# A change to a kernel

A Trainium2 kernel in Tile for eight cores. Each change is traced through the code before it is run; then its result is given, and at the end why.

## The inputs

From the reference program:

~~~python
kernel_name = 'mk_conv_preact_d1_conv_nchw64_f793cb'
~~~

The reference program's inputs, by name, type and shape, before any split over the cores:

~~~text
x: bfloat16 [8, 64, 224, 224]
L0_conv_W_id: bfloat16 [64, 64, 3, 3]
L0_conv_b_id: bfloat16 [64]
L0_conv_W_dl: bfloat16 [64, 64]
L0_conv_b_dl: bfloat16 [64]
L0_conv_W_al: bfloat16 [64, 64]
L0_conv_b_al: bfloat16 [64]
L0_conv_W1_low: bfloat16 [4, 64]
L0_conv_W2_low: bfloat16 [64, 4]
L0_conv_W_dh: bfloat16 [192, 192]
L0_conv_b_dh: bfloat16 [192]
L0_conv_W_ah: bfloat16 [192, 192]
L0_conv_b_ah: bfloat16 [192]
L0_conv_W1_high: bfloat16 [12, 192]
L0_conv_W2_high: bfloat16 [192, 12]
L0_conv_W_enc: bfloat16 [64, 256, 3, 3]
L0_conv_b_enc: bfloat16 [64]
~~~

## The kernel

This version passes the check below.

~~~python
import numpy as np
import ml_dtypes
import concourse.bass as bass
import concourse.tile as tile
from concourse import mybir
from concourse.libnrt import (
    PhysicalAddress,
    get_dma_mask_from_physical,
    logical_to_physical_core_id,
)
BF = mybir.dt.bfloat16
F32 = mybir.dt.float32
ALU = mybir.AluOpType
ACTF = mybir.ActivationFunctionType
AX = mybir.AxisListType
NC = 8
H = W = 224
C = 64
RS = H // NC
HALF = RS // 2
NK = HALF // 2
GN_N = 2 * H * W
EPS = 1e-5
DEC_LO = [-0.07576571478927333, -0.02963552764599851, 0.49761866763201545, 0.8037387518059161, 0.29785779560527736, -0.09921954357684722, -0.012603967262037833, 0.0322231006040427]
DEC_HI = [-0.0322231006040427, -0.012603967262037833, 0.09921954357684722, 0.29785779560527736, -0.8037387518059161, 0.49761866763201545, 0.02963552764599851, -0.07576571478927333]
MX = [0, 0, 6, 0, 0, 1, 1, 4, 5, 1, 3, 0, 0, 0, 3, 2]
MY = [0, 1, 0, 5, 2, 0, 2, 0, 0, 6, 0, 4, 6, 3, 5, 2]
def input_shard_spec():
    return {}
def _dilate(f, d):
    g = np.zeros((len(f) - 1) * d + 1)
    g[::d] = f
    return g
def _tables():
    base = np.convolve(_dilate(DEC_LO, 1), _dilate(DEC_LO, 2))
    gL = np.convolve(base, _dilate(DEC_LO, 4))
    gH = np.convolve(base, _dilate(DEC_HI, 4))
    n = H
    circ = {}
    for name, g in (("L", gL), ("H", gH)):
        m = np.zeros((n, n))
        for k, v in enumerate(g):
            m[np.arange(n), (np.arange(n) + k) % n] += v
        circ[name] = m
    def basis(u):
        b = np.cos(np.pi * u * (np.arange(n) + 0.5) / n) / np.sqrt(n)
        return b * np.sqrt(2.0) if u != 0 else b
    bs = np.stack([basis(u * 32) for u in range(7)], axis=1)
    proj = np.concatenate([circ["L"].T @ bs, circ["H"].T @ bs], axis=1)
    f = np.zeros((NC, 80, 2, 2, 74))
    for r in range(NC):
        for q in range(40):
            for par in range(2):
                rel = 2 * q + par if q < 39 else -2 + par
                for g in range(2):
                    dst = f[r, 40 * g + q, par, g]
                    for rho in range(30):
                        k = rel + 1 - rho
                        row = RS * r - 1 + rho
                        if 0 <= k < len(gL) and 0 <= row < H:
                            dst[2 * rho] = gL[k]
                            dst[2 * rho + 1] = gH[k]
                    if 0 <= rel < RS:
                        dst[60:74] = proj[RS * r + rel]
    ind = np.zeros((NC, 10, 4, W))
    for r in range(NC):
        for t, row in enumerate((RS * r, RS * r + 5, RS * r + 5, RS * r + RS - 1)):
            for dy in range(3):
                for dx in range(3):
                    for w in range(W):
                        ind[r, dy * 3 + dx, t, w] = 0 <= row + dy - 1 < H and 0 <= w + dx - 1 < W
            ind[r, 9, t, :] = 1
    hm = np.ones((NC, 128, 2))
    hm[0, :, 0] = 0
    hm[NC - 1, :, 1] = 0
    wf = np.zeros((112, 2, 462))
    for h in range(2):
        rows = slice(112 * h, 112 * h + 112)
        wf[:, h, 0:224] = circ["L"].T[rows]
        wf[:, h, 224:448] = circ["H"].T[rows]
        wf[:, h, 448:462] = proj[rows]
    psum = proj.sum(axis=0)
    d8 = (np.outer(psum, psum) / NC).reshape(2, 7, 2, 7).transpose(0, 2, 1, 3).reshape(196)
    dsum = np.array([bs[:, MX[g]].sum() * bs[:, MY[g]].sum() for g in range(16)])
    mask = np.zeros((49, 256))
    cf = np.zeros((128, 420))
    for o in range(256):
        g = o // 4 if o < 64 else (o - 64) // 12
        mask[MX[g] * 7 + MY[g], o] = 1
        if o < 64:
            cf[o, 384] = dsum[g]
        else:
            cf[(o - 64) % 96, 385 + (o - 64) // 96] = dsum[g]
    cf[:, 0:128] = np.kron(np.eye(64), np.ones((2, 2))) / GN_N
    for i in range(2):
        for c in range(64):
            for j in range(2):
                cf[i * 64 + c, 128 + 128 * i + j * 64 + c] = 1
    cf[:, 387] = 1.0
    gains = {"L": gL.sum(), "H": gH.sum()}
    for half, hh in enumerate("LH"):
        for kt, ww in enumerate("LH"):
            cf[64 * half : 64 * half + 64, 388 + kt] = -gains[hh] * gains[ww]
    for p in range(9):
        cf[p, 390 + p] = 1.0
    for p in range(128):
        cf[p, 400 + p % 2] = 1.0
        cf[p, 402 + p % 4] = 1.0
    cg = np.zeros((64, 452))
    cg[:, 0:196] = d8[None, :]
    cg[0:49, 196:452] = mask
    bf = ml_dtypes.bfloat16
    return dict(
        pf=f.reshape(NC, 80, 296).astype(bf),
        pi=ind.reshape(NC, 10, 896).astype(bf),
        hm=hm.astype(np.float32),
        wf=wf.reshape(112, 924).astype(bf),
        cf=cf.astype(np.float32),
        cg=cg.astype(np.float32),
        cb=np.eye(128).astype(bf),
    )
def kernel(tc, ins, outs):
    nc = tc.nc
    P = {k.replace("L0_conv_", ""): v for k, v in ins.items()}
    x = ins["x"]
    out = outs[0]
    T = _tables()
    dram = {k: nc.inline_tensor(v, name="tab_" + k) for k, v in T.items()}
    groups = [list(range(NC))]
    PE = nc.tensor
    V = nc.vector
    S = nc.scalar
    G = nc.gpsimd
    ET = mybir.EngineType
    from contextlib import ExitStack
    with ExitStack() as es:
        es.enter_context(tc.manual_schedule(engines={ET.PE, ET.Activation, ET.DVE, ET.SP}))
        cp = es.enter_context(tc.sbuf_pool(name="cp", bufs=1))
        pA = es.enter_context(tc.psum_pool(name="pA", bufs=2))
        pB = es.enter_context(tc.psum_pool(name="pB", bufs=2))
        pC = es.enter_context(tc.psum_pool(name="pC", bufs=2))
        pid = nc.sync.partition_id()
        X = [cp.tile([128, 30, W], BF, name=f"X{p}") for p in range(4)]
        S1 = cp.tile([112, 2, 74, 64], BF, name="S1")
        bands = cp.tile([128, 30, 2, W], BF, name="bands")
        E = cp.tile([128, NK, 448], BF, name="E")
        cfT = cp.tile([128, 420], F32, name="cfT")
        cgT = cp.tile([64, 452], F32, name="cgT")
        cbT = cp.tile([128, 128], BF, name="cbT")
        pfT = cp.tile([80, 296], BF, name="pfT")
        indT = cp.tile([128, 4, W], BF, name="indT")
        hmT = cp.tile([128, 2], F32, name="hmT")
        wfT = cp.tile([112, 924], BF, name="wfT")
        junk = cp.tile([128, 8, W], BF, name="junk")
        x0s = ExitStack()
        x0p = x0s.enter_context(tc.sbuf_pool(name="x0p", bufs=1))
        x0 = x0p.tile([80, 32, 2, W], BF, name="x0")
        WidN = x0p.tile([64, 576], BF, name="WidN")
        WencN = x0p.tile([64, 2304], BF, name="WencN")
        WalN = cp.tile([64, 64], BF, name="WalN")
        WahN = x0p.tile([96, 2, 192], BF, name="WahN")
        WdlN = cp.tile([64, 64], BF, name="WdlN")
        WdhN = x0p.tile([96, 2, 192], BF, name="WdhN")
        W1lN = cp.tile([4, 64], BF, name="W1lN")
        W1hN = cp.tile([12, 192], BF, name="W1hN")
        W2lN = cp.tile([64, 4], BF, name="W2lN")
        W2hN = cp.tile([96, 2, 12], BF, name="W2hN")
        bvec = cp.tile([128, 8], BF, name="bvec")
        Bt = cp.tile([128, 64], BF, name="Bt")
        wz = x0p.tile([128, 512], BF, name="wz")
        V.memset(wz[:], 0.0)
        V.memset(Bt[:], 0.0)
        V.memset(bvec[:], 0.0)
        V.memset(indT[:], 0.0)
        ident = cbT
        S.dma_start(out=cbT[:], in_=dram["cb"][:, :])
        S.dma_start(out=WdlN[:], in_=P["W_dl"][:, :])
        S.dma_start(out=WdhN[:], in_=P["W_dh"][:, :].rearrange("(k p) c -> p k c", k=2))
        S.dma_start(out=cfT[:], in_=dram["cf"][:, :])
        S.dma_start(out=cgT[:], in_=dram["cg"][:, :])
        xv = x[:, :, :, :].rearrange("b c (r q two) w -> b r q c two w", r=NC, two=2)
        xr = x[:, :, :, :].rearrange("b c (r h) w -> b c r h w", r=NC)
        nb1 = (pid + 1) % NC
        nb2 = (pid + 2) % NC
        nb7 = (pid + 7) % NC
        def load_rows(p, a, b):
            nc.sync.dma_start(
                out=X[p][:, 1 + a : 1 + b, :],
                in_=xr[2 * p : 2 * p + 2, :, bass.ds(pid, 1), a:b].rearrange("b c o h w -> (b c) (o h) w"),
            )
        def load_halo(p):
            nc.sync.dma_start(
                out=X[p][:, 0:1, :],
                in_=xr[2 * p : 2 * p + 2, :, bass.ds(nb7, 1), 27:28].rearrange("b c o h w -> (b c) (o h) w"),
            )
            nc.sync.dma_start(
                out=X[p][:, 29:30, :],
                in_=xr[2 * p : 2 * p + 2, :, bass.ds(nb1, 1), 0:1].rearrange("b c o h w -> (b c) (o h) w"),
            )
        def load_x0(blk, lo, n, q0, c0, c1):
            for g in range(2):
                nc.sync.dma_start(
                    out=x0[40 * g + lo : 40 * g + lo + n, c0:c1, :, :],
                    in_=xv[0, bass.ds(blk, 1), q0 : q0 + n, 32 * g + c0 : 32 * g + c1].rearrange("o q c t w -> (o q) c t w"),
                )
        load_rows(0, 0, 14)
        load_rows(0, 14, 28)
        nc.sync.dma_start(out=pfT[:], in_=dram["pf"][bass.ds(pid, 1), :, :].rearrange("o p e -> (o p) e"))
        load_x0(nb7, 39, 1, 13, 0, 32)
        for c0, c1 in ((0, 9), (9, 21), (21, 32)):
            load_x0(pid, 0, 14, 0, c0, c1)
            load_x0(nb1, 14, 14, 0, c0, c1)
            load_x0(nb2, 28, 11, 0, c0, c1)
        nc.sync.dma_start(out=wfT[:], in_=dram["wf"][:, :])
        nc.sync.dma_start(out=hmT[:], in_=dram["hm"][bass.ds(pid, 1), :, :].rearrange("o p e -> (o p) e"))
        load_halo(0)
        nc.sync.dma_start(out=WencN[:], in_=P["W_enc"][:, :, :, :].rearrange("o c a b -> o (c a b)"))
        nc.sync.dma_start(out=WidN[:], in_=P["W_id"][:, :, :, :].rearrange("o c a b -> o (c a b)"))
        nc.sync.dma_start(out=WalN[:], in_=P["W_al"][:, :])
        nc.sync.dma_start(out=WahN[:], in_=P["W_ah"][:, :].rearrange("(k p) c -> p k c", k=2))
        nc.sync.dma_start(out=indT[0:10], in_=dram["pi"][bass.ds(pid, 1), :, :].rearrange("o p (a b) -> (o p) a b", a=4))
        for p in range(1, 4):
            load_rows(p, 0, 14)
            load_rows(p, 14, 28)
            load_halo(p)
        G.dma_start(out=W1lN[:], in_=P["W1_low"][:, :])
        G.dma_start(out=W1hN[:], in_=P["W1_high"][:, :])
        G.dma_start(out=W2lN[:], in_=P["W2_low"][:, :])
        G.dma_start(out=W2hN[:], in_=P["W2_high"][:, :].rearrange("(k p) c -> p k c", k=2))
        col = lambda nm, a, b: P[nm][a:b].rearrange("(p one) -> p one", one=1)
        G.dma_start(out=bvec[0:64, 1:2], in_=col("b_dl", 0, 64))
        G.dma_start(out=bvec[0:96, 2:3], in_=col("b_dh", 0, 96))
        G.dma_start(out=bvec[0:96, 3:4], in_=col("b_dh", 96, 192))
        G.dma_start(out=bvec[0:64, 0:1], in_=col("b_id", 0, 64))
        G.dma_start(out=bvec[64:128, 0:1], in_=col("b_id", 0, 64))
        G.dma_start(out=bvec[0:64, 4:5], in_=col("b_al", 0, 64))
        G.dma_start(out=bvec[0:96, 5:6], in_=col("b_ah", 0, 96))
        G.dma_start(out=bvec[0:96, 6:7], in_=col("b_ah", 96, 192))
        G.dma_start(out=Bt[9:10, :], in_=P["b_enc"][:].rearrange("(one p) -> one p", one=1))
        Gm = cfT[:, 0:128]
        Rm = [cfT[:, 128:256], cfT[:, 256:384]]
        DCOL = cfT[0:96, 384:387]
        ONE = cfT[:, 387:388]
        NGAIN = cfT[:, 388:390]
        I9 = cfT[0:9, 390:399]
        SEL2 = cfT[:, 400:402]
        SEL4 = cfT[:, 402:406]
        D8 = cgT[:, 0:196]
        MASK = cgT[0:49, 196:452]
        def warm(n):
            for _ in range(n):
                ps = pA.tile([128, 512], F32, name="psWm", tag="a")
                PE.matmul(ps[:], wz[:, 0:128], wz[:], start=True, stop=True)
        W1T = cp.tile([96, 3, 12], BF, name="W1T")
        W2T = cp.tile([12, 3, 96], BF, name="W2T")
        WdT = cp.tile([64, 4, 192], BF, name="WdT")
        Wt = cp.tile([128, 9, 64], BF, name="Wt")
        WencT = x0p.tile([96, 3, 9, 64], BF, name="WencT")
        id2 = cp.tile([128, 64], BF, name="id2")
        bv = cp.tile([128, 8], F32, name="bv")
        bdD = cp.tile([96, 3], F32, name="bdD")
        V.memset(W1T[:], 0.0)
        V.memset(W2T[:], 0.0)
        V.memset(WencT[64:96, 0], 0.0)
        spl = ((0, 5), (5, 9))
        def id_transposes(s):
            t0, t1 = spl[s]
            ps = pA.tile([128, 8, 64], F32, name="psW", tag="a")
            for t in range(t0, t1):
                for hh in range(2):
                    PE.matmul(ps[64 * hh : 64 * hh + 64, t - t0, :], WidN[:, t::9], ident[0:64, 0:64], start=True, stop=True)
            V.tensor_copy(Wt[:, t0:t1], ps[:, 0 : t1 - t0, :])
        def enc_transposes(blk, s):
            k0, kn = ((0, 64), (64, 96), (160, 96))[blk]
            t0, t1 = spl[s]
            ps = pA.tile([128, 8, 64], F32, name="psE", tag="a")
            for t in range(t0, t1):
                PE.matmul(ps[0:kn, t - t0, :], WencN[:, k0 * 9 + t : (k0 + kn) * 9 : 9], ident[0:64, 0:64], start=True, stop=True)
            S.copy(WencT[0:kn, blk, t0:t1], ps[0:kn, 0 : t1 - t0, :])
        def wd_transposes():
            ps = pA.tile([128, 512], F32, name="psM", tag="a")
            PE.matmul(ps[0:64, 0:64], WdlN[:], ident[0:64, 0:64], start=True, stop=True)
            for k in range(2):
                PE.matmul(ps[0:64, 192 + 96 * k : 288 + 96 * k], WdhN[:, k, 0::3], ident[0:96, 0:96], start=True, stop=True)
            V.tensor_copy(WdT[:, 0, 0:64], ps[0:64, 0:64])
            V.tensor_copy(WdT[:, 1, :], ps[0:64, 192:384])
            ps = pA.tile([128, 512], F32, name="psM", tag="a")
            for b in range(1, 3):
                for k in range(2):
                    PE.matmul(ps[0:64, 192 * (b - 1) + 96 * k : 192 * (b - 1) + 96 * k + 96], WdhN[:, k, b::3], ident[0:96, 0:96], start=True, stop=True)
            V.tensor_copy(WdT[:, 2:4, :], ps[0:64, 0:384].rearrange("p (a b) -> p a b", a=2))
        def mlp_transposes():
            ps = pA.tile([128, 512], F32, name="psM", tag="a")
            PE.matmul(ps[0:64, 0:4], W1lN[:], ident[0:4, 0:4], start=True, stop=True)
            for k in range(2):
                PE.matmul(ps[0:96, 12 + 12 * k : 24 + 12 * k], W1hN[:, 96 * k : 96 * k + 96], ident[0:12, 0:12], start=True, stop=True)
            PE.matmul(ps[0:4, 64:128], W2lN[:], ident[0:64, 0:64], start=True, stop=True)
            for k in range(2):
                PE.matmul(ps[0:12, 128 + 96 * k : 224 + 96 * k], W2hN[:, k, :], ident[0:96, 0:96], start=True, stop=True)
            V.tensor_copy(W1T[0:64, 0, 0:4], ps[0:64, 0:4])
            V.tensor_copy(W1T[:, 1:3, :], ps[0:96, 12:36].rearrange("p (a b) -> p a b", a=2))
            V.tensor_copy(W2T[0:4, 0, 0:64], ps[0:4, 64:128])
            V.tensor_copy(W2T[:, 1:3, :], ps[0:12, 128:320].rearrange("p (a b) -> p a b", a=2))
        st = cp.tile([128, 4, 2], F32, name="st")
        sa = cp.tile([128, 4, 2], F32, name="sa")
        bn = cp.tile([128, 4, 14, 6], F32, name="bn")
        mv = cp.tile([128, 4, 3], F32, name="mv")
        def stat_v(p, q):
            V.bn_stats(bn[:, p, q], X[p][:, 1 + 2 * q : 3 + 2 * q, :].rearrange("p a b -> p (a b)"))
        def stat_a(p, na):
            src = X[p][:, 29 - na : 29, :]
            S.activation(junk[:, 0:na], src, ACTF.Square, accum_out=sa[:, p, 1:2])
            S.activation(junk[:, 0:na], src, ACTF.Identity, accum_out=sa[:, p, 0:1])
        def stat_end(p, na):
            nd = RS - na
            V.bn_aggr(mv[:, p, 0:2], bn[:, p, 0 : nd // 2])
            V.scalar_tensor_tensor(mv[:, p, 2:3], mv[:, p, 0:1], mv[:, p, 0:1], mv[:, p, 1:2], ALU.mult, ALU.add)
            if na:
                V.scalar_tensor_tensor(st[:, p, 0:1], mv[:, p, 0:1], float(nd * W), sa[:, p, 0:1], ALU.mult, ALU.add)
                V.scalar_tensor_tensor(st[:, p, 1:2], mv[:, p, 2:3], float(nd * W), sa[:, p, 1:2], ALU.mult, ALU.add)
            else:
                V.tensor_scalar(st[:, p, :], mv[:, p, 0:3:2], float(nd * W), None, ALU.mult)
        def allgather(dst, src):
            with tc.collective(replica_groups=groups, sems=1, shared_outs=[dst]) as cc:
                inc = cc.remote_dma_broadcast_einops(dst, src, remote_sem=cc.sems[0], repeat="R v e -> S (R v) e")
                cc.wait_inc(cc.sems[0], inc, acquire=[dst])
        def exchange(p0, n):
            nv = 2 * n
            ps = pC.tile([128, 512], F32, name="psX", tag="c")
            PE.matmul(ps[0:nv, 0:128], st[:, p0 : p0 + n, :].rearrange("p a b -> p (a b)"), Gm, start=True, stop=True)
            mine = cp.tile([nv, 128], F32, name=f"mine{p0}")
            V.tensor_copy(mine[:], ps[0:nv, 0:128])
            every = cp.tile([8 * nv, 128], F32, name=f"every{p0}")
            allgather(every[:], mine[:])
            return every
        mean = cp.tile([128, 5], F32, name="mean")
        rstd = cp.tile([128, 5], F32, name="rstd")
        sdv = cp.tile([128, 5], F32, name="sdv")
        shift = cp.tile([128, 5], F32, name="shift")
        cbias = cp.tile([128, 2, 4], F32, name="cbias")
        Wc = cp.tile([128, 4, 64], BF, name="Wc")
        edge = cp.tile([128, 4, 4], F32, name="edge")
        dummy = cp.tile([1, 1], F32, name="dummy")
        def affine(ps, cols, n, after=None):
            src = ps[:, 0 : 2 * n].rearrange("p (a b) -> p a b", b=2)
            sc = cp.tile([128, 2, n], F32, name=f"sc{cols.start}")
            dm = mean[:, cols]
            V.tensor_copy(dm, src[:, :, 0])
            V.tensor_tensor(sc[:, 0], dm, dm, ALU.mult)
            V.tensor_tensor(sc[:, 1], src[:, :, 1], sc[:, 0], ALU.subtract)
            V.tensor_scalar(sc[:, 1], sc[:, 1], 0.0, EPS, ALU.max, ALU.add)
            S.activation(sdv[:, cols], sc[:, 1], ACTF.Sqrt)
            if after:
                after()
            V.reciprocal(rstd[:, cols], sdv[:, cols])
            V.scalar_tensor_tensor(shift[:, cols], dm, -1.0, rstd[:, cols], ALU.mult, ALU.mult)
        def fold(p0, n):
            sl = slice(p0, p0 + n)
            ps2 = pC.tile([128, 512], F32, name="psR2", tag="c")
            for i in range(2):
                PE.matmul(ps2[:, 4 * i : 4 * i + n], Rm[i], mean[:, sl], start=True, stop=True)
            V.tensor_scalar(cbias[:, :, sl], ps2[:, 0:8].rearrange("p (a b) -> p a b", a=2)[:, :, 0:n], bv[:, 0:1], None, ALU.add)
            for p in range(p0, p0 + n):
                V.scalar_tensor_tensor(Wc[:, p, :], id2[:], sdv[:, p : p + 1], Wt[:, 4, :], ALU.mult, ALU.add)
        def norm_halo(p):
            for e in range(2):
                V.tensor_tensor(edge[:, p, 2 * e : 2 * e + 1], rstd[:, p : p + 1], hmT[:, e : e + 1], ALU.mult)
                V.tensor_tensor(edge[:, p, 2 * e + 1 : 2 * e + 2], shift[:, p : p + 1], hmT[:, e : e + 1], ALU.mult)
                row = 29 * e
                V.tensor_scalar(X[p][:, row, :], X[p][:, row, :], edge[:, p, 2 * e : 2 * e + 1], edge[:, p, 2 * e + 1 : 2 * e + 2], ALU.mult, ALU.add)
        def norm(p, a, b):
            V.tensor_scalar(X[p][:, a:b, :], X[p][:, a:b, :], rstd[:, p : p + 1], shift[:, p : p + 1], ALU.mult, ALU.add)
        fv = pfT[:].rearrange("p (a b) -> p a b", a=2)
        S1e = [S1[:, h].rearrange("p k (g c) -> p c g k", g=2) for h in range(2)]
        ev = [0]
        def step1(c0, n):
            for h in range(2):
                ps = pB.tile([128, 512], F32, name="ps1", tag=f"b{ev[0] % 2}")
                for ci in range(n):
                    for par in range(2):
                        PE.matmul(
                            ps[0:112, 148 * ci : 148 * ci + 148],
                            x0[:, c0 + ci, par, 112 * h : 112 * h + 112],
                            fv[:, par, :],
                            start=par == 0,
                            stop=par == 1,
                        )
                eng = S.copy if ev[0] % 2 else V.tensor_copy
                eng(S1e[h][:, c0 : c0 + n], ps[0:112, 0 : 148 * n].rearrange("p (c g k) -> p c g k", g=2, k=74))
                ev[0] += 1
        bsh = cp.tile([128, 2, 3], F32, name="bsh")
        scl = cp.tile([128, 3], F32, name="scl")
        def step2(rho):
            ps = pC.tile([128, 512], F32, name="ps2", tag="c")
            for h in range(2):
                PE.matmul(ps[:, 0:448], S1[:, h, 2 * rho : 2 * rho + 2, :].rearrange("p a b -> p (a b)"), wfT[:, 462 * h : 462 * h + 448], start=h == 0, stop=h == 1)
            e = 1 if rho == 0 else 2 if rho == 29 else 0
            for kt in range(2):
                S.activation(bands[:, rho, kt, :], ps[:, 224 * kt : 224 * kt + 224], ACTF.Identity, bias=bsh[:, kt, e : e + 1], scale=scl[:, e : e + 1])
        rng = {0: (slice(1, 224), slice(0, 223)), 1: (slice(0, 224), slice(0, 224)), 2: (slice(0, 223), slice(1, 224))}
        taps = [4, 1, 7, 0, 3, 6, 2, 5, 8]
        Weff = cp.tile([128, 2, 9, 64], BF, name="Weff")
        lk = cp.tile([128, 448], F32, name="lk")
        def enc(k):
            ps = pA.tile([128, 2, W], F32, name="psEn", tag="a")
            for n, (kt, t) in enumerate([(kt, t) for kt in range(2) for t in taps]):
                dy, dx = divmod(t, 3)
                oc, ic = rng[dx]
                for j in range(2):
                    r0 = 14 * j + 2 * k + dy
                    PE.matmul(ps[64 * j : 64 * j + 64, :, oc], Weff[:, kt, t, :], bands[:, r0 : r0 + 2, kt, ic], start=n == 0, stop=False)
            for j in range(2):
                t0 = 0 if (j == 0 and k == 0) else 2 if (j == 1 and k == NK - 1) else 1
                PE.matmul(ps[64 * j : 64 * j + 64], Bt[:], indT[:, t0 : t0 + 2, :], start=False, stop=True)
            pf = ps[:].rearrange("p a b -> p (a b)")
            S.activation(lk[:], pf, ACTF.Copy, scale=0.01)
            V.tensor_tensor(E[:, k, :], pf, lk[:], ALU.max)
        def conv(k, p):
            pt = [pB.tile([128, 512], F32, name=f"pt{i}", tag=f"b{i}") for i in range(2)]
            for n, t in enumerate(taps):
                dy, dx = divmod(t, 3)
                oc, ic = rng[dx]
                for j in range(2):
                    for i in range(2):
                        r0 = 14 * j + 2 * k + dy
                        hs = slice(64 * i, 64 * i + 64)
                        w = Wc[hs, p, :] if t == 4 else Wt[hs, t, :]
                        PE.matmul(
                            pt[i][64 * j : 64 * j + 64, 0:448].rearrange("p (a b) -> p a b", a=2)[:, :, oc],
                            w,
                            X[p][hs, r0 : r0 + 2, ic],
                            start=n == 0,
                            stop=n == 8,
                        )
            return pt
        def evict(k, p, pt, stage, pp):
            for i in range(2):
                V.scalar_tensor_tensor(stage[:, pp, i, :], pt[i][:, 0:448], cbias[:, i, p : p + 1], E[:, k, :], ALU.add, ALU.add)
        warm(10)
        wd_transposes()
        S.activation(dummy[:], wz[0:1, 0:1], ACTF.Sqrt)
        NA = 8
        for q in range(10):
            stat_v(0, q)
        stat_a(0, NA)
        stat_end(0, NA)
        for c0 in (0, 3, 6):
            step1(c0, 3)
        ev0 = exchange(0, 1)
        for c0 in (9, 12, 15, 18):
            step1(c0, 3)
        mlp_transposes()
        V.tensor_copy(bv[:], bvec[:])
        V.tensor_tensor(bdD[:], bv[0:96, 1:4], DCOL, ALU.mult)
        V.tensor_copy(id2[0:64, :], ident[0:64, 0:64])
        V.tensor_copy(id2[64:128, :], ident[64:128, 64:128])
        for c0 in (21, 24):
            step1(c0, 3)
        psd = pC.tile([128, 512], F32, name="psd", tag="c")
        PE.matmul(psd[:, 0:2], ev0[:], SEL2[0:16, :], start=True, stop=True)
        PE.matmul(psd[0:64, 2:4], ev0[:, 0:64], SEL2[0:16, :], start=True, stop=True)
        PE.matmul(psd[64:128, 2:4], ev0[:, 0:64], SEL2[0:16, :], start=True, stop=True)
        src = psd[:, 0:4].rearrange("p (a b) -> p a b", b=2)
        sc = cp.tile([128, 2, 2], F32, name="sc0")
        c5 = slice(0, 5, 4)
        V.tensor_copy(mean[:, c5], src[:, :, 0])
        V.tensor_tensor(sc[:, 0], mean[:, c5], mean[:, c5], ALU.mult)
        V.tensor_tensor(sc[:, 1], src[:, :, 1], sc[:, 0], ALU.subtract)
        V.tensor_scalar(sc[:, 1], sc[:, 1], 0.0, EPS, ALU.max, ALU.add)
        S.activation(sdv[:, c5], sc[:, 1], ACTF.Sqrt)
        step1(27, 3)
        step1(30, 2)
        m0, a0 = mean[:, 4:5], rstd[:, 4:5]
        V.reciprocal(rstd[:, c5], sdv[:, c5])
        WdS = cp.tile([64, 4, 192], BF, name="WdS")
        nm0 = cp.tile([64, 1], F32, name="nm0")
        V.tensor_scalar(WdS[:, 0, 0:64], WdT[:, 0, 0:64], rstd[0:64, 4:5], None, ALU.mult)
        V.tensor_scalar(WdS[:, 1:4, :], WdT[:, 1:4, :], rstd[0:64, 4:5], None, ALU.mult)
        V.tensor_scalar(nm0[:], mean[0:64, 4:5], -1.0, None, ALU.mult)
        S.activation(dummy[:], wz[0:1, 0:1], ACTF.Sigmoid)
        psz = pC.tile([128, 512], F32, name="psz", tag="c")
        psz4 = psz[0:64, 0:196].rearrange("p (h a u v) -> p h a u v", h=2, a=2, u=7)
        for hu in range(2):
            for u in range(7):
                for h in range(2):
                    PE.matmul(
                        psz4[:, hu, :, u, :],
                        S1[:, h, 60 + 7 * hu + u, :],
                        wfT[:, 462 * h + 448 : 462 * h + 462],
                        start=h == 0,
                        stop=h == 1,
                    )
        zg = cp.tile([64, 4, 49], BF, name="zg")
        V.scalar_tensor_tensor(zg[:].rearrange("p a b -> p (a b)"), D8, nm0[:], psz[0:64, 0:196], ALU.mult, ALU.add)
        V.tensor_copy(scl[:, 0:1], a0)
        for e in range(2):
            V.tensor_tensor(scl[:, 1 + e : 2 + e], a0, hmT[:, e : e + 1], ALU.mult)
        for kt in range(2):
            V.tensor_scalar(bsh[:, kt, :], scl[:], m0, NGAIN[:, kt : kt + 1], ALU.mult, ALU.mult)
        enc_transposes(0, 0)
        psp = pA.tile([128, 512], F32, name="psp", tag="a")
        PE.matmul(psp[0:49, 0:64], zg[:, 0, :], WdS[:, 0, 0:64], start=True, stop=True)
        for b in range(3):
            PE.matmul(psp[0:49, 64:256], zg[:, 1 + b, :], WdS[:, 1 + b, :], start=b == 0, stop=b == 2)
        pm = x0p.tile([49, 256], F32, name="pm")
        V.tensor_tensor(pm[:], psp[0:49, 0:256], MASK, ALU.mult)
        step2(0)
        psy = pA.tile([128, 512], F32, name="psy", tag="a")
        PE.matmul(psy[0:1, 0:256], ONE[0:49, :], pm[:], start=True, stop=True)
        ymine = x0p.tile([1, 256], F32, name="ymine")
        V.tensor_copy(ymine[:], psy[0:1, 0:256])
        yall = cp.tile([8, 256], F32, name="yall")
        allgather(yall[:], ymine[:])
        step2(1)
        step2(2)
        step2(3)
        V.scalar_tensor_tensor(shift[:, 0:1], mean[:, 0:1], -1.0, rstd[:, 0:1], ALU.mult, ALU.mult)
        norm_halo(0)
        norm(0, 1, 29)
        id_transposes(0)
        id_transposes(1)
        psq = pC.tile([128, 512], F32, name="psq", tag="c")
        for k, o0 in enumerate((0, 64, 160)):
            PE.matmul(psq[0:96, k : k + 1], yall[:, o0 : o0 + 96], ONE[0:8, :], start=True, stop=True)
        yv = cp.tile([96, 3], BF, name="yv")
        V.tensor_tensor(yv[:], psq[0:96, 0:3], bdD[:], ALU.add)
        step2(14)
        psh = pC.tile([128, 512], F32, name="psh", tag="c")
        PE.matmul(psh[0:12, 0:1], W1T[:, 0, :], yv[:, 0:1], start=True, stop=True)
        for k in range(2):
            PE.matmul(psh[0:12, 1:2], W1T[:, 1 + k, :], yv[:, 1 + k : 2 + k], start=k == 0, stop=k == 1)
        hid = cp.tile([12, 2], BF, name="hid")
        V.tensor_scalar(hid[:], psh[0:12, 0:2], 0.0, None, ALU.max)
        enc_transposes(0, 1)
        pss = pC.tile([128, 512], F32, name="pss", tag="c")
        PE.matmul(pss[0:96, 0:1], W2T[:, 0, :], hid[:, 0:1], start=True, stop=True)
        for k in range(2):
            PE.matmul(pss[0:96, 1 + k : 2 + k], W2T[:, 1 + k, :], hid[:, 1:2], start=True, stop=True)
        sg = cp.tile([96, 3], F32, name="sg")
        S.activation(sg[:], pss[0:96, 0:3], ACTF.Sigmoid)
        S.activation(dummy[:], wz[0:1, 0:1], ACTF.Sqrt)
        for blk in range(1, 3):
            for s in range(2):
                enc_transposes(blk, s)
        sWl = x0p.tile([64, 64], BF, name="sWl")
        sWh = x0p.tile([96, 2, 192], BF, name="sWh")
        sba = x0p.tile([96, 3, 9], BF, name="sba")
        V.tensor_scalar(sWl[:], WalN[:], sg[0:64, 0:1], None, ALU.mult)
        for k in range(2):
            V.tensor_scalar(sWh[:, k], WahN[:, k], sg[:, 1 + k : 2 + k], None, ALU.mult)
        for blk in range(3):
            V.tensor_scalar(sba[:, blk], ONE[0:96, :].to_broadcast([96, 9]), sg[:, blk : blk + 1], bv[0:96, 4 + blk : 5 + blk], ALU.mult, ALU.mult)
        for kt in range(2):
            for s, (t0, t1) in enumerate(spl):
                ps = pA.tile([128, 8, 64], F32, name="psF", tag="a")
                if kt == 0:
                    PE.matmul(ps[0:64, 0 : t1 - t0, :], sWl[:], WencT[0:64, 0, t0:t1, :], start=True, stop=True)
                    hb = ((64, 1),)
                else:
                    hb = ((0, 0), (64, 2))
                for p0, b in hb:
                    for k in range(2):
                        PE.matmul(ps[p0 : p0 + 64, 0 : t1 - t0, :], sWh[:, k, b::3], WencT[:, 1 + k, t0:t1, :], start=k == 0, stop=k == 1)
                (S.copy if s else V.tensor_copy)(Weff[:, kt, t0:t1], ps[:, 0 : t1 - t0, :])
        for rho in (15, 16, 17):
            step2(rho)
        b9 = x0p.tile([9, 9, 64], F32, name="b9")
        for t0, t1 in spl:
            ps9 = pC.tile([128, 8, 64], F32, name="ps9", tag="c")
            for blk in range(3):
                PE.matmul(ps9[0:9, 0 : t1 - t0, :], sba[:, blk, :], WencT[:, blk, t0:t1, :], start=blk == 0, stop=blk == 2)
            V.tensor_tensor(b9[:, t0:t1], ps9[0:9, 0 : t1 - t0, :], I9[:, t0:t1].rearrange("p (a one) -> p a one", one=1).to_broadcast([9, t1 - t0, 64]), ALU.mult)
        with nc.allow_low_precision("bias row"):
            V.tensor_reduce(Bt[0:9, :], b9[:].rearrange("p t o -> p o t"), AX.X, ALU.add)
        x0s.close()
        stg = es.enter_context(tc.sbuf_pool(name="stg", bufs=3))
        lnd = es.enter_context(tc.sbuf_pool(name="lnd", bufs=2))
        ov = out[:, :, :, :].rearrange("b o (r j k) w -> r j o b (k w)", r=NC, j=2)
        nship = [0]
        def ship(k, p0, n, stage):
            nb = 2 * n
            land = lnd.tile([128, 7, 4, 448], BF, name="land")
            inc = sum(
                get_dma_mask_from_physical(logical_to_physical_core_id(r, 0), logical_to_physical_core_id(0, 0)).bit_count()
                for r in range(1, NC)
            )
            with tc.collective(
                replica_groups=groups, sems=1, shared_outs=[land[:]], alternate_barrier_sems=True, stream=f"ship{nship[0] % 2}"
            ) as cc:
                nship[0] += 1
                for arm in tc.SwitchCoreId([ET.Pool, ET.SP], n=128):
                    lg = arm.logical
                    r = lg % NC
                    if r == 0:
                        cc.wait_entry_barrier(synchronizes=[land[:]])
                        cc.wait_inc(cc.sems[0], inc, acquire=[land[:]])
                        for rr in range(NC):
                            for j in range(2):
                                src = (
                                    stage[64 * j : 64 * j + 64, 0:n].rearrange("p a b e -> p (a b) e")
                                    if rr == 0
                                    else land[64 * j : 64 * j + 64, rr - 1, 0:nb]
                                )
                                nc.sync.dma_start(
                                    out=ov[rr, j, :, 2 * p0 : 2 * p0 + nb, 448 * k : 448 * k + 448],
                                    in_=src,
                                )
                    else:
                        tgt = PhysicalAddress.from_phys(logical_to_physical_core_id(lg - r, arm.node_id_4), node_id=arm.node_id_4)
                        mask = get_dma_mask_from_physical(arm.pa.phys, tgt.phys)
                        cc.remote_dma(
                            land[:, r - 1, 0:nb].rearrange("p a e -> p (a e)"),
                            stage[:, 0:n].rearrange("p a b e -> p (a b e)"),
                            remote_sem=cc.sems[0],
                            pid=tgt.pnc,
                            routing_id=tgt.rid,
                            dma_engine_mask=mask,
                        )
        def new_stage():
            return stg.tile([128, 2, 2, 448], BF, name="stage")
        fold(0, 1)
        enc(0)
        pt = conv(0, 0)
        stage = new_stage()
        evict(0, 0, pt, stage, 0)
        ship(0, 0, 1, stage)
        for q in range(10):
            stat_v(1, q)
        stat_a(1, NA)
        stat_end(1, NA)
        ev1 = exchange(1, 1)
        for rho in (4, 5, 18, 19):
            step2(rho)
        for p in (2, 3):
            for q in range(10):
                stat_v(p, q)
            stat_a(p, NA)
            stat_end(p, NA)
        ev2 = exchange(2, 2)
        psr = pC.tile([128, 512], F32, name="psr", tag="c")
        PE.matmul(psr[:, 0:2], ev1[:], SEL2[0:16, :], start=True, stop=True)
        affine(psr, slice(1, 2), 1)
        fold(1, 1)
        norm_halo(1)
        norm(1, 1, 29)
        pt = conv(0, 1)
        stage = new_stage()
        evict(0, 1, pt, stage, 0)
        ship(0, 1, 1, stage)
        enc(1)
        psr = pC.tile([128, 512], F32, name="psr", tag="c")
        PE.matmul(psr[:, 0:4], ev2[:], SEL4[0:32, :], start=True, stop=True)
        affine(psr, slice(2, 4), 2)
        fold(2, 2)
        for p in (2, 3):
            norm_halo(p)
            norm(p, 1, 29)
        units = [(0, 1)] + [(k, hh) for k in range(1, NK) for hh in range(2)]
        for k, hh in units:
            stage = new_stage()
            for pp in range(2):
                pt = conv(k, 2 * hh + pp)
                evict(k, 2 * hh + pp, pt, stage, pp)
                if hh == 0 and pp == 0 and k < NK - 1:
                    for rho in (2 * k + 4, 2 * k + 5, 2 * k + 18, 2 * k + 19):
                        if rho < 14 or rho > 17:
                            step2(rho)
            if hh == 0 and k < NK - 1:
                enc(k + 1)
            ship(k, 2 * hh, 2, stage)
~~~

## The check

Each version is built for the chip and then run in the instruction-level simulator with its race detector on. The run must end, and the outputs must be finite and agree with the reference within bounds. A version can fail by a data race, a semaphore race, a deadlock, NaN or inf, wrong values, a read of memory that it has not written, or a refusal by the build. The simulator fills memory that was never written with NaN and refuses most reads of bytes that still belong to an earlier tile. Tile gives a tile its slot at its first write; tiles of one tag take their slots in the order in which the code first writes them, while other ready work may be reordered; a deadlock over slots is found when the kernel is built.

## Change 1, to the kernel above

~~~diff
--- before.py
+++ after.py
@@ -167,7 +167,7 @@
         W2hN = cp.tile([96, 2, 12], BF, name="W2hN")
         bvec = cp.tile([128, 8], BF, name="bvec")
         Bt = cp.tile([128, 64], BF, name="Bt")
-        wz = x0p.tile([128, 512], BF, name="wz")
+        wz = cp.tile([128, 512], BF, name="wz")
         V.memset(wz[:], 0.0)
         V.memset(Bt[:], 0.0)
         V.memset(bvec[:], 0.0)
@@ -197,9 +197,9 @@
                 out=X[p][:, 29:30, :],
                 in_=xr[2 * p : 2 * p + 2, :, bass.ds(nb1, 1), 0:1].rearrange("b c o h w -> (b c) (o h) w"),
             )
-        def load_x0(blk, lo, n, q0, c0, c1):
+        def load_x0(blk, lo, n, q0, c0, c1, eng=nc.sync):
             for g in range(2):
-                nc.sync.dma_start(
+                eng.dma_start(
                     out=x0[40 * g + lo : 40 * g + lo + n, c0:c1, :, :],
                     in_=xv[0, bass.ds(blk, 1), q0 : q0 + n, 32 * g + c0 : 32 * g + c1].rearrange("o q c t w -> (o q) c t w"),
                 )
@@ -341,6 +341,7 @@
         Wc = cp.tile([128, 4, 64], BF, name="Wc")
         edge = cp.tile([128, 4, 4], F32, name="edge")
         dummy = cp.tile([1, 1], F32, name="dummy")
+        oneb = cp.tile([128, 1], BF, name="oneb")
         def affine(ps, cols, n, after=None):
             src = ps[:, 0 : 2 * n].rearrange("p (a b) -> p a b", b=2)
             sc = cp.tile([128, 2, n], F32, name=f"sc{cols.start}")
@@ -436,8 +437,9 @@
         def evict(k, p, pt, stage, pp):
             for i in range(2):
                 V.scalar_tensor_tensor(stage[:, pp, i, :], pt[i][:, 0:448], cbias[:, i, p : p + 1], E[:, k, :], ALU.add, ALU.add)
-        warm(10)
+        warm(14)
         wd_transposes()
+        warm(12)
         S.activation(dummy[:], wz[0:1, 0:1], ACTF.Sqrt)
         NA = 8
         for q in range(10):
@@ -446,16 +448,16 @@
         stat_end(0, NA)
         for c0 in (0, 3, 6):
             step1(c0, 3)
+            warm(1)
         ev0 = exchange(0, 1)
         for c0 in (9, 12, 15, 18):
             step1(c0, 3)
-        mlp_transposes()
+            warm(1)
         V.tensor_copy(bv[:], bvec[:])
         V.tensor_tensor(bdD[:], bv[0:96, 1:4], DCOL, ALU.mult)
         V.tensor_copy(id2[0:64, :], ident[0:64, 0:64])
         V.tensor_copy(id2[64:128, :], ident[64:128, 64:128])
-        for c0 in (21, 24):
-            step1(c0, 3)
+        V.tensor_copy(oneb[:], ONE)
         psd = pC.tile([128, 512], F32, name="psd", tag="c")
         PE.matmul(psd[:, 0:2], ev0[:], SEL2[0:16, :], start=True, stop=True)
         PE.matmul(psd[0:64, 2:4], ev0[:, 0:64], SEL2[0:16, :], start=True, stop=True)
@@ -463,20 +465,30 @@
         src = psd[:, 0:4].rearrange("p (a b) -> p a b", b=2)
         sc = cp.tile([128, 2, 2], F32, name="sc0")
         c5 = slice(0, 5, 4)
+        step1(21, 3)
         V.tensor_copy(mean[:, c5], src[:, :, 0])
         V.tensor_tensor(sc[:, 0], mean[:, c5], mean[:, c5], ALU.mult)
         V.tensor_tensor(sc[:, 1], src[:, :, 1], sc[:, 0], ALU.subtract)
         V.tensor_scalar(sc[:, 1], sc[:, 1], 0.0, EPS, ALU.max, ALU.add)
         S.activation(sdv[:, c5], sc[:, 1], ACTF.Sqrt)
-        step1(27, 3)
-        step1(30, 2)
+        step1(24, 3)
         m0, a0 = mean[:, 4:5], rstd[:, 4:5]
         V.reciprocal(rstd[:, c5], sdv[:, c5])
         WdS = cp.tile([64, 4, 192], BF, name="WdS")
         nm0 = cp.tile([64, 1], F32, name="nm0")
+        V.tensor_scalar(nm0[:], mean[0:64, 4:5], -1.0, None, ALU.mult)
         V.tensor_scalar(WdS[:, 0, 0:64], WdT[:, 0, 0:64], rstd[0:64, 4:5], None, ALU.mult)
         V.tensor_scalar(WdS[:, 1:4, :], WdT[:, 1:4, :], rstd[0:64, 4:5], None, ALU.mult)
-        V.tensor_scalar(nm0[:], mean[0:64, 4:5], -1.0, None, ALU.mult)
+        step1(27, 3)
+        mlp_transposes()
+        V.tensor_copy(scl[:, 0:1], a0)
+        for e in range(2):
+            V.tensor_tensor(scl[:, 1 + e : 2 + e], a0, hmT[:, e : e + 1], ALU.mult)
+        for kt in range(2):
+            V.tensor_scalar(bsh[:, kt, :], scl[:], m0, NGAIN[:, kt : kt + 1], ALU.mult, ALU.mult)
+        V.scalar_tensor_tensor(shift[:, 0:1], mean[:, 0:1], -1.0, rstd[:, 0:1], ALU.mult, ALU.mult)
+        norm_halo(0)
+        step1(30, 2)
         S.activation(dummy[:], wz[0:1, 0:1], ACTF.Sigmoid)
         psz = pC.tile([128, 512], F32, name="psz", tag="c")
         psz4 = psz[0:64, 0:196].rearrange("p (h a u v) -> p h a u v", h=2, a=2, u=7)
@@ -492,54 +504,45 @@
                     )
         zg = cp.tile([64, 4, 49], BF, name="zg")
         V.scalar_tensor_tensor(zg[:].rearrange("p a b -> p (a b)"), D8, nm0[:], psz[0:64, 0:196], ALU.mult, ALU.add)
-        V.tensor_copy(scl[:, 0:1], a0)
-        for e in range(2):
-            V.tensor_tensor(scl[:, 1 + e : 2 + e], a0, hmT[:, e : e + 1], ALU.mult)
-        for kt in range(2):
-            V.tensor_scalar(bsh[:, kt, :], scl[:], m0, NGAIN[:, kt : kt + 1], ALU.mult, ALU.mult)
-        enc_transposes(0, 0)
-        psp = pA.tile([128, 512], F32, name="psp", tag="a")
+        warm(1)
+        psp = pC.tile([128, 512], F32, name="psp", tag="c")
         PE.matmul(psp[0:49, 0:64], zg[:, 0, :], WdS[:, 0, 0:64], start=True, stop=True)
         for b in range(3):
             PE.matmul(psp[0:49, 64:256], zg[:, 1 + b, :], WdS[:, 1 + b, :], start=b == 0, stop=b == 2)
-        pm = x0p.tile([49, 256], F32, name="pm")
+        pm = x0p.tile([49, 256], BF, name="pm")
         V.tensor_tensor(pm[:], psp[0:49, 0:256], MASK, ALU.mult)
-        step2(0)
-        psy = pA.tile([128, 512], F32, name="psy", tag="a")
-        PE.matmul(psy[0:1, 0:256], ONE[0:49, :], pm[:], start=True, stop=True)
+        id_transposes(0)
+        psy = pC.tile([128, 512], F32, name="psy", tag="c")
+        PE.matmul(psy[0:1, 0:256], oneb[0:49, :], pm[:], start=True, stop=True)
         ymine = x0p.tile([1, 256], F32, name="ymine")
         V.tensor_copy(ymine[:], psy[0:1, 0:256])
         yall = cp.tile([8, 256], F32, name="yall")
         allgather(yall[:], ymine[:])
-        step2(1)
-        step2(2)
-        step2(3)
-        V.scalar_tensor_tensor(shift[:, 0:1], mean[:, 0:1], -1.0, rstd[:, 0:1], ALU.mult, ALU.mult)
-        norm_halo(0)
-        norm(0, 1, 29)
-        id_transposes(0)
+        norm(0, 1, 15)
+        norm(0, 15, 29)
+        for rho in (0, 1, 2, 3):
+            step2(rho)
         id_transposes(1)
-        psq = pC.tile([128, 512], F32, name="psq", tag="c")
+        psq = pB.tile([128, 512], F32, name="psq", tag="b0")
         for k, o0 in enumerate((0, 64, 160)):
             PE.matmul(psq[0:96, k : k + 1], yall[:, o0 : o0 + 96], ONE[0:8, :], start=True, stop=True)
         yv = cp.tile([96, 3], BF, name="yv")
         V.tensor_tensor(yv[:], psq[0:96, 0:3], bdD[:], ALU.add)
         step2(14)
-        psh = pC.tile([128, 512], F32, name="psh", tag="c")
+        psh = pB.tile([128, 512], F32, name="psh", tag="b1")
         PE.matmul(psh[0:12, 0:1], W1T[:, 0, :], yv[:, 0:1], start=True, stop=True)
         for k in range(2):
             PE.matmul(psh[0:12, 1:2], W1T[:, 1 + k, :], yv[:, 1 + k : 2 + k], start=k == 0, stop=k == 1)
         hid = cp.tile([12, 2], BF, name="hid")
         V.tensor_scalar(hid[:], psh[0:12, 0:2], 0.0, None, ALU.max)
-        enc_transposes(0, 1)
-        pss = pC.tile([128, 512], F32, name="pss", tag="c")
+        step2(15)
+        pss = pB.tile([128, 512], F32, name="pss", tag="b0")
         PE.matmul(pss[0:96, 0:1], W2T[:, 0, :], hid[:, 0:1], start=True, stop=True)
         for k in range(2):
             PE.matmul(pss[0:96, 1 + k : 2 + k], W2T[:, 1 + k, :], hid[:, 1:2], start=True, stop=True)
         sg = cp.tile([96, 3], F32, name="sg")
         S.activation(sg[:], pss[0:96, 0:3], ACTF.Sigmoid)
-        S.activation(dummy[:], wz[0:1, 0:1], ACTF.Sqrt)
-        for blk in range(1, 3):
+        for blk in range(3):
             for s in range(2):
                 enc_transposes(blk, s)
         sWl = x0p.tile([64, 64], BF, name="sWl")
@@ -548,8 +551,8 @@
         V.tensor_scalar(sWl[:], WalN[:], sg[0:64, 0:1], None, ALU.mult)
         for k in range(2):
             V.tensor_scalar(sWh[:, k], WahN[:, k], sg[:, 1 + k : 2 + k], None, ALU.mult)
-        for blk in range(3):
-            V.tensor_scalar(sba[:, blk], ONE[0:96, :].to_broadcast([96, 9]), sg[:, blk : blk + 1], bv[0:96, 4 + blk : 5 + blk], ALU.mult, ALU.mult)
+        step2(16)
+        step2(17)
         for kt in range(2):
             for s, (t0, t1) in enumerate(spl):
                 ps = pA.tile([128, 8, 64], F32, name="psF", tag="a")
@@ -562,8 +565,9 @@
                     for k in range(2):
                         PE.matmul(ps[p0 : p0 + 64, 0 : t1 - t0, :], sWh[:, k, b::3], WencT[:, 1 + k, t0:t1, :], start=k == 0, stop=k == 1)
                 (S.copy if s else V.tensor_copy)(Weff[:, kt, t0:t1], ps[:, 0 : t1 - t0, :])
-        for rho in (15, 16, 17):
-            step2(rho)
+        for blk in range(3):
+            V.tensor_scalar(sba[:, blk], ONE[0:96, :].to_broadcast([96, 9]), sg[:, blk : blk + 1], bv[0:96, 4 + blk : 5 + blk], ALU.mult, ALU.mult)
+        pt = conv(0, 0)
         b9 = x0p.tile([9, 9, 64], F32, name="b9")
         for t0, t1 in spl:
             ps9 = pC.tile([128, 8, 64], F32, name="ps9", tag="c")
@@ -572,14 +576,13 @@
             V.tensor_tensor(b9[:, t0:t1], ps9[0:9, 0 : t1 - t0, :], I9[:, t0:t1].rearrange("p (a one) -> p a one", one=1).to_broadcast([9, t1 - t0, 64]), ALU.mult)
         with nc.allow_low_precision("bias row"):
             V.tensor_reduce(Bt[0:9, :], b9[:].rearrange("p t o -> p o t"), AX.X, ALU.add)
-        x0s.close()
-        stg = es.enter_context(tc.sbuf_pool(name="stg", bufs=3))
-        lnd = es.enter_context(tc.sbuf_pool(name="lnd", bufs=2))
+        fold(0, 1)
+        pools = {}
         ov = out[:, :, :, :].rearrange("b o (r j k) w -> r j o b (k w)", r=NC, j=2)
         nship = [0]
-        def ship(k, p0, n, stage):
+        def ship(k, b0, n, stage):
             nb = 2 * n
-            land = lnd.tile([128, 7, 4, 448], BF, name="land")
+            land = pools["lnd"].tile([128, 7, 4, 448], BF, name="land")
             inc = sum(
                 get_dma_mask_from_physical(logical_to_physical_core_id(r, 0), logical_to_physical_core_id(0, 0)).bit_count()
                 for r in range(1, NC)
@@ -602,7 +605,7 @@
                                     else land[64 * j : 64 * j + 64, rr - 1, 0:nb]
                                 )
                                 nc.sync.dma_start(
-                                    out=ov[rr, j, :, 2 * p0 : 2 * p0 + nb, 448 * k : 448 * k + 448],
+                                    out=ov[rr, j, :, b0 : b0 + nb, 448 * k : 448 * k + 448],
                                     in_=src,
                                 )
                     else:
@@ -617,26 +620,25 @@
                             dma_engine_mask=mask,
                         )
         def new_stage():
-            return stg.tile([128, 2, 2, 448], BF, name="stage")
-        fold(0, 1)
+            return pools["stg"].tile([128, 2, 2, 448], BF, name="stage")
+        S.activation(dummy[:], wz[0:1, 0:1], ACTF.Sqrt)
+        x0s.close()
+        pools["stg"] = es.enter_context(tc.sbuf_pool(name="stg", bufs=3))
+        pools["lnd"] = es.enter_context(tc.sbuf_pool(name="lnd", bufs=2))
+        for q in range(7):
+            stat_v(1, q)
         enc(0)
-        pt = conv(0, 0)
         stage = new_stage()
         evict(0, 0, pt, stage, 0)
         ship(0, 0, 1, stage)
-        for q in range(10):
+        for q in range(7, 10):
             stat_v(1, q)
         stat_a(1, NA)
         stat_end(1, NA)
-        ev1 = exchange(1, 1)
         for rho in (4, 5, 18, 19):
             step2(rho)
-        for p in (2, 3):
-            for q in range(10):
-                stat_v(p, q)
-            stat_a(p, NA)
-            stat_end(p, NA)
-        ev2 = exchange(2, 2)
+        ev1 = exchange(1, 1)
+        enc(1)
         psr = pC.tile([128, 512], F32, name="psr", tag="c")
         PE.matmul(psr[:, 0:2], ev1[:], SEL2[0:16, :], start=True, stop=True)
         affine(psr, slice(1, 2), 1)
@@ -646,8 +648,32 @@
         pt = conv(0, 1)
         stage = new_stage()
         evict(0, 1, pt, stage, 0)
-        ship(0, 1, 1, stage)
-        enc(1)
+        ship(0, 2, 1, stage)
+        state = dict(enc=1, step2=1)
+        def chunk(k, hh, mid=None):
+            stage = new_stage()
+            for pp in range(2):
+                pt = conv(k, 2 * hh + pp)
+                evict(k, 2 * hh + pp, pt, stage, pp)
+                if pp == 0 and mid:
+                    mid()
+            ship(k, 4 * hh, 2, stage)
+        def nxt(k):
+            for rho in (2 * k + 2, 2 * k + 3, 2 * k + 16, 2 * k + 17):
+                if rho < 14 or rho > 17:
+                    step2(rho)
+            enc(k)
+        def stats23(p):
+            for q in range(10):
+                stat_v(p, q)
+            stat_a(p, NA)
+            stat_end(p, NA)
+        chunk(1, 0, lambda: nxt(2))
+        stats23(2)
+        chunk(2, 0, lambda: nxt(3))
+        stats23(3)
+        ev2 = exchange(2, 2)
+        chunk(3, 0)
         psr = pC.tile([128, 512], F32, name="psr", tag="c")
         PE.matmul(psr[:, 0:4], ev2[:], SEL4[0:32, :], start=True, stop=True)
         affine(psr, slice(2, 4), 2)
@@ -655,16 +681,13 @@
         for p in (2, 3):
             norm_halo(p)
             norm(p, 1, 29)
-        units = [(0, 1)] + [(k, hh) for k in range(1, NK) for hh in range(2)]
-        for k, hh in units:
-            stage = new_stage()
-            for pp in range(2):
-                pt = conv(k, 2 * hh + pp)
-                evict(k, 2 * hh + pp, pt, stage, pp)
-                if hh == 0 and pp == 0 and k < NK - 1:
-                    for rho in (2 * k + 4, 2 * k + 5, 2 * k + 18, 2 * k + 19):
-                        if rho < 14 or rho > 17:
-                            step2(rho)
-            if hh == 0 and k < NK - 1:
-                enc(k + 1)
-            ship(k, 2 * hh, 2, stage)
+        chunk(0, 1, lambda: nxt(4))
+        chunk(1, 1)
+        chunk(4, 0, lambda: nxt(5))
+        chunk(2, 1)
+        chunk(5, 0, lambda: nxt(6))
+        chunk(3, 1)
+        chunk(6, 0)
+        chunk(4, 1)
+        chunk(5, 1)
+        chunk(6, 1)
~~~

### Trace

1. Hunks in order.
 - `wz` moves from `x0p` to `cp` (1024 B per partition).
 - `load_x0` gains `eng=nc.sync`; no call passes another engine.
 - New tile `oneb` [128,1] BF in `cp`.
 - `warm(10)` becomes 14, with 12 more after `wd_transposes()` and single ones between `step1` calls (pA tag "a").
 - `mlp_transposes()` moves to after `step1(27, 3)`; `V.tensor_copy(oneb[:], ONE)` appears; the later `step1` calls are spread out.
 - The `scl`, `bsh`, `shift[:, 0:1]` and `norm_halo(0)` lines move before `psz`.
 - `psp` and `psy` go from pA "a" to pC "c"; `pm` becomes BF; `psy` uses `oneb`.
 - `norm(0)` is split at row 15; `step2(0..3)` are grouped; `psq`, `psh`, `pss` move to pB "b0", "b1", "b0".
 - `enc_transposes` are gathered; the `sba` loop moves after the `Weff` fill; `step2(15..17)` move up.
 - `pt = conv(0, 0)` is placed before `b9`; `fold(0, 1)` is placed after the `Bt` reduce.
 - `stg` and `lnd` are held in `pools`; `ship` takes `b0`, an index on the `b` axis of `out`, in place of `p0`.
 - The tail is rewritten with `chunk`, `nxt`, `stats23`.

2. Space. Does `cp` still fit with `stg` and `lnd`? `X` is 53760 B, `S1` 18944, `bands` 26880, `E` 6272, and the rest brings `cp` to about 134 KB. `stg` is 3 × 3584 = 10752 and `lnd` 2 × 25088 = 50176. The sum is about 195,000 B. The Trainium skill's SBUF page gives about 208 KiB usable, 212,992 B, so the growth of 1056 B is far from the limit. PSUM tags are unchanged: 2 + 2 × 2 + 2 = 8 banks.

3. `wz` and `warm`. `V.memset(wz[:], 0.0)` is still the first writer, before any `warm`. Each `psWm` tile is written by one PE instruction and has no reader, so its slot frees when the matmul completes. The last read of `wz` is the `dummy` activation, before `x0s.close()`, and `wz` now outlives that pool in any case. Closed.

4. `oneb`. Its writer is `V.tensor_copy(oneb[:], ONE)`, where `ONE` is `cfT[:, 387:388]`, loaded by DMA. The reader `PE.matmul(psy[0:1, 0:256], oneb[0:49, :], pm[:], ...)` comes later. Both operands are bf16 and the output is fp32 in PSUM. Legal. Rounding of `pm` to bf16 perturbs only the gating vector, whose `yv` is already bf16.

5. Tag "c" rotation, two slots. Order: `psX`, `psd`, `psz`, `psp`, `psy`, then `ps2` tiles. `psz` is read by the `zg` line before `psp` is written; `psp` is read by the `pm` line before `psy`; `psy` is read by `ymine` before `step2(0)`. Each tile's last reader is written before the tile two places later. No slot cycle.

6. Tags "b0" and "b1". `psq` is read by `yv`, `psh` by `hid`, `pss` by `sg`, all before `conv(0, 0)`. The `pt` pair is then held until `evict(0, 0, pt, stage, 0)`. Between them come `ps9` (c), fold's `psR2` (c), and `enc(0)` (a); none takes b0 or b1. Closed.

7. `mlp_transposes` moved later: its results `W1T` and `W2T` are first read at `psh` and `pss`, after the new place. `WdT` comes from `wd_transposes`, still early. `norm_halo(0)` reads `rstd[:, 0:1]`, written by `V.reciprocal(rstd[:, c5], ...)` with `c5 = slice(0, 5, 4)`, which is columns 0 and 4, and `shift[:, 0:1]`, written on the line just before. Closed.

8. `conv(0, 0)` moved up. What does it read? For n = 0, `taps[0]` is 4, so `w = Wc[hs, p, :] if t == 4 else Wt[hs, t, :]` selects `Wc[0:64, 0, :]` and `Wc[64:128, 0, :]` in the very first four matmuls. `Wt` is complete after `id_transposes(0)` and `id_transposes(1)`. `X[0]` is normalised by `norm(0, 1, 15)`, `norm(0, 15, 29)` and `norm_halo(0)`.
 Who writes `Wc[:, 0, :]`? The only writer in the file is in `fold`: `V.scalar_tensor_tensor(Wc[:, p, :], id2[:], sdv[:, p : p + 1], Wt[:, 4, :], ALU.mult, ALU.add)`. `Wc = cp.tile([128, 4, 64], BF, name="Wc")` has no memset.

9. Is there a `fold(0, 1)` before that `conv`? The diff adds exactly one, after `V.tensor_reduce(Bt[0:9, :], ...)`, and deletes the old one that stood before `enc(0)`. Order in the new text: `sba` loop, `pt = conv(0, 0)`, `b9` and two `ps9` groups, `Bt` reduce, `fold(0, 1)`. The read therefore precedes the only write of `Wc[:, 0, :]`. Dependencies are tracked in code order, so this pair becomes a write after a read: `fold` waits for `conv`, not `conv` for `fold`. PE is also a manually scheduled engine, and fold's own `psR2` matmuls come after the `conv` matmuls in PE order. Nothing can move the write ahead.
 `fold(1, 1)` and `fold(2, 2)` write columns 1, 2 and 3 only, and later still. At this point no byte of `Wc` has been written at all, so the tile has not even had the first write that would give it a slot.

10. Would the value matter if it got through? Unwritten SBUF is filled with NaN, and the centre tap enters every output of pair 0, row group 0. But the read itself is the first event, in the stationary operand of the first `conv` matmul, before `evict` could carry NaN to an output.

11. Remaining places. `cbias[:, :, 0:1]` is read by `evict` after `fold(0, 1)`, so that operand is in order. `ship(0, 2, 1)` equals the old 2 × 1; `4 * hh` equals the old 2 × (2 hh). `step2` coverage: 0-3, 14-17, then 4, 5, 18, 19; `nxt(2)` gives 6, 7, 20, 21; `nxt(4)` gives 10, 11, 24, 25; `nxt(6)` skips 14 and 15 and gives 28, 29. `enc(2)` needs rows 4-7 and 18-21, all present. The chunks cover k = 1..6 for both halves plus (0, 1), each after its `enc`. `pools["stg"]` and `pools["lnd"]` are set before the first `new_stage`. Columns 2 and 3 of `Wc` are folded before `chunk(0, 1)`, and column 1 before `conv(0, 1)`.

12. Weighing. The slot orders, spaces and index rewrites close. One fault stands and is certain on every schedule: `conv(0, 0)` reads `Wc[:, 0, :]` before `fold(0, 1)`, its only writer. The forecast is a failure met first as a read of memory that was never written; NaN on the way would be the consequence, and a build-time complaint about a tile read without a writer is a less likely form of the same fault.

Verdict before the run: it reads memory that it has not written, or goes out of bounds (chance of passing: 3 in 100).

### Result

The version read memory that it had not written, or went out of bounds.

~~~text
concourse.bass_interp.WorkerFailure: Worker process crashed during simulation: 1 (exit code 1), 2 (exit code 1), 3 (exit code 1), 4 (exit code 1), 5 (exit code 1), 6 (exit code 1), 7 (exit code 1), 8 (exit code 1)
Worker 1 raised RuntimeError: Attempt to read data for sbuf tensor Wc_228 (id: 52) accessed memory that's uninitialized
(The other workers' errors are in this exception's `raised`, and on stderr.)
~~~

## Trying a fix

Steps 8 and 9 of the trace found this fault. `Wc_228` in the message is the tile named `Wc`, and "uninitialized" is the read of `Wc[hs, 0, :]` in `conv(0, 0)` ahead of `fold(0, 1)`. The repair must put the fold first.

~~~diff
--- before.py
+++ after.py
@@ -568,4 +568,5 @@
         for blk in range(3):
             V.tensor_scalar(sba[:, blk], ONE[0:96, :].to_broadcast([96, 9]), sg[:, blk : blk + 1], bv[0:96, 4 + blk : 5 + blk], ALU.mult, ALU.mult)
+        fold(0, 1)
         pt = conv(0, 0)
         b9 = x0p.tile([9, 9, 64], F32, name="b9")
@@ -577,5 +578,4 @@
         with nc.allow_low_precision("bias row"):
             V.tensor_reduce(Bt[0:9, :], b9[:].rearrange("p t o -> p o t"), AX.X, ALU.add)
-        fold(0, 1)
         pools = {}
         ov = out[:, :, :, :].rearrange("b o (r j k) w -> r j o b (k w)", r=NC, j=2)
~~~

`fold(0, 1)` now writes `Wc[:, 0, :]` before `conv(0, 0)` reads it. Its inputs `mean`, `sdv`, `bv`, `id2` and `Wt` are all written earlier. `psR2` is read out before the two `ps9` tiles take their slots of tag "c", and no space is added. The remaining risk is a second fault in the rewritten tail, whose collectives now stand in another order; the counts of rows and chunks there close. Chance of passing: 87 in 100.

The patched version passed the check.

The run confirms that `fold(0, 1)` before `conv(0, 0)` cures the fault in the simulator; the patched version was not run on a chip. Only the fold's late place in the change is given up. By the code it could stand anywhere after `id_transposes(0)` and before `conv(0, 0)`.

## Why change 1 failed

Tile takes its dependencies in code order, so a read needs an earlier write of the same bytes; a writer placed after it only waits for the read. The rule rests on the trace's account of Tile, the code and the message. Before the change `fold(0, 1)` stood ahead of `enc(0)` and `conv(0, 0)`, which protected these lines. On a chip (not run) the code gives the same order, so the centre tap would multiply by bytes that `fold(0, 1)` had not yet written.

The trace in hindsight. The forecast was right. Steps 8 and 9 decided it, and both hold. The result settles the doubt left in step 12: the failure came in the simulation, as a refused read, with no build complaint about the writerless read and before any NaN was reported. The patched version keeps the slot, index and space changes that steps 2 to 7 and 11 closed; its check found no fault in them, for the simulator only. Step 9's remark on `Wc` having no slot yet was not needed, and the message does not bear on it.

To carry over. When a consumer call is hoisted over other blocks, list each buffer that it reads and find the writer of the exact slice in code order; a tile filled column by column by a helper such as `fold` must have that helper's call for that column hoisted too, unless the call already stands ahead of the consumer's new place.
